# Adaptive layer-norm transformer layer with relative-position attention and gated experts

A Trainium2 kernel in raw Bass, and a series of changes to it. Each change is traced through the code, then its result is given.

The kernel runs eight batches of one layer: a modulated norm, 16-head attention with position terms, then nine expert blocks of which eight are weighted by a top-two gate. Each engine has its own queue, and counting semaphores order every hand-over, including hand-overs within the vector queue. For the scores, `qk` and `ends_qk` are each split into three bf16 parts in `part`; SP sends them through DRAM and stacks them into `q_rows` and `k_rows` for PE. While batch b is in its expert phase, the vector queue already prepares batch b + 1. Buffers are shared over time: `norm1` also serves as half of `pv_part`, `qk` as `ctx_rows`, and `ends_qk` lies inside `probs`.

## The inputs

The reference program's inputs, by name, type and shape:

~~~text
L0_attn_x: float32 [8, 512, 128]
L0_attn_Wq: float32 [128, 128]
L0_attn_bq: float32 [128]
L0_attn_Wk: float32 [128, 128]
L0_attn_bk: float32 [128]
L0_attn_Wv: float32 [128, 128]
L0_attn_bv: float32 [128]
L0_attn_Wo: float32 [128, 128]
L0_attn_bo: float32 [128]
L0_attn_Wpk: float32 [128, 128]
L0_attn_bpk: float32 [128]
L0_attn_Wpq: float32 [128, 128]
L0_attn_bpq: float32 [128]
L0_attn_rel_emb: float32 [128, 128]
L0_ffn_gate_w: float32 [8, 128]
L0_ffn_expert_gate: float32 [8, 352, 128]
L0_ffn_expert_up: float32 [8, 352, 128]
L0_ffn_expert_down: float32 [8, 128, 352]
L0_ffn_shared_gate: float32 [352, 128]
L0_ffn_shared_up: float32 [352, 128]
L0_ffn_shared_down: float32 [128, 352]
L0_c: float32 [8, 128]
L0_wmod: float32 [128, 768]
~~~

## The kernel

This version passes the check below. Parts that the changes do not touch are left out, as marked.

~~~python
import numpy as np
import concourse.bass as bass
from concourse import mybir
from contextlib import ExitStack
F32 = mybir.dt.float32
BF16 = mybir.dt.bfloat16
ALU = mybir.AluOpType
ACT = mybir.ActivationFunctionType
AX = mybir.AxisListType
B, T, C = 8, 512, 128
H, D = 16, 8
P = 128
NB = T // P
R = P // D
NA = P // R
SPAN = 64
E, F = 8, 352
NE = E + 1
FC = [(0, 128), (128, 128), (256, 96)]
NF = len(FC)
SCALE = float(1.0 / np.sqrt(np.float32(D * 3)))
EPS = 1e-5
EW = 256
WIN = 256
SLOTS = 4
QUAD = 4
CHUNKS = NB * H // QUAD
C2P_SLOTS = 4
HG = 4
SEL = P // NB
VW = H * (D + 1) + SEL - D - 1
CONST = 64
ROWS = CONST + 9
TAB_V = (-48, -112)
TAB_W = 176
CHAIN = 96
CHAIN_PREP = 9
def adaln_layer(nc, x, wq, wk, wv, wo, wpk, wpq, rel, rel_rev, cols, k_cols, bv, gate_w, w_gate, w_up,
                w_down, c, wmod, ident, place, own_head, own_quad, skew_mask, index,
                gather, out):
    ctx = ExitStack()
    with ctx:
        def sb(name, shape, dt=F32):
            return ctx.enter_context(nc.sbuf_tensor(name, shape, dt))
        def sem(name):
            return ctx.enter_context(nc.semaphore(name))
        parts_dram = nc.dram_tensor("parts", [3, P, 2, T], BF16, kind="Internal").ap()
        ends_dram = nc.dram_tensor("end_parts", [3, 2 * H, 2, T], BF16, kind="Internal").ap()
        skew_dram = nc.dram_tensor("c2p_windows", [H, NB, P, WIN], F32, kind="Internal")
        rows_dram = nc.dram_tensor("position_rows", [P, 2, EW], F32, kind="Internal")
        w_in = sb("w_in", [P, 6, P])
        cols_sb = sb("cols_sb", [P, 6])
        qcols = sb("qcols", [P, H])
        bv_sb = sb("bv_sb", [P, P])
        gw_sb = sb("gw_sb", [P, E])
        wg_sb = sb("wg_sb", [P, NE, F])
        wu_sb = sb("wu_sb", [P, NE, F])
        wd_sb = sb("wd_sb", [P, NE, NF, C])
        c_sb = sb("c_sb", [P, B])
        mod_in = sb("mod_in", [P, B])
        id_sb = sb("id_sb", [P, P])
        place_sb = sb("place_sb", [P, R])
        own_sb = sb("own_sb", [P, H])
        index_sb = sb("index_sb", [P, E])
        ones_c = sb("ones_c", [P, P])
        eps_sb = sb("eps_sb", [P, 1])
        own4_sb = sb("own4_sb", [P, QUAD])
        mask_sb = sb("mask_sb", [P, P])
        wx = sb("wx", [P, H, P])
        tab = [sb(f"tab{side}", [P, H, TAB_W]) for side in range(2)]
        pk_quad = sb("pk_quad", [P, QUAD, P])
        mods = sb("mods", [P, B, 6])
        mod_t = sb("mod_t", [P, B, 2])
        mod_cur = sb("mod_cur", [P, 6])
        mod_next = sb("mod_next", [P, 6])
        ends = sb("ends", [P, 2, 2 * H])
        x_in = sb("x_in", [P, T])
        norm1, hT = sb("norm1", [P, 2, T]), sb("hT", [P, T])
        xc1, rstd1 = norm1[:, 0, :], norm1[:, 1, :]
        xc2, rstd2, h2 = sb("xc2", [P, T]), sb("rstd2", [P, T]), sb("h2", [P, T])
        qk = sb("qk", [P, 2, T])
        part = [sb(f"part{i}", [P, 2, T], BF16) for i in range(3)]
        e_part = [p[0:2 * H, :, :] for p in part]
        q_rows = sb("q_rows", [ROWS, H, T], BF16)
        k_rows = [sb(f"k_rows{side}", [ROWS, H, T], BF16) for side in range(2)]
# ... lines 86 to 102 left out
        ctxT, y_sb, x_res = rstd2, xc2, h2
        pv_part = norm1[:, 0, :], norm1[:, 1, :], rstd2, xc2
        ctx_rows = qk
        probs_flat = probs[:, :, :, :, :].rearrange("p s i n k -> p (s i n k)")
        pT_flat = pT_sb[:, :, :].rearrange("p n q -> p (n q)")
        hid = probs_flat[:, 0:2 * NF * T].rearrange("p (u t) -> p u t", t=T)
        ends_qk = probs_flat[0:2 * H, 2 * NF * T:(2 * NF + 2) * T].rearrange("p (u t) -> p u t", t=T)
        sg = pT_flat[:, 0:2 * T].rearrange("p (u t) -> p u t", t=T)
        acc = pT_flat[:, 2 * T:2 * T + NB * C].rearrange("p (n c) -> p n c", n=NB)
        ext = probs_flat[:, 0:2 * EW].rearrange("p (i w) -> p i w", i=2)
        pos = probs_flat[:, 2 * EW:2 * EW + 2 * P].rearrange("p (i s) -> p i s", i=2)
        wm_sb = probs_flat[:, 6 * EW:6 * EW + 6 * P].rearrange("p (i n) -> p i n", i=6)
        rel_sb = pT_flat[:, 0:2 * P].rearrange("p (i n) -> p i n", i=2)
        ps = ctx.enter_context(nc.psum_tensor("ps", [P, 8, T], F32))
        S = ps[:, 0:4, :]
        PT0, XB, VB = 4, 6, 7
        loads, tabs, parts_out = sem("loads"), sem("tabs"), sem("parts_out")
        ones_rows, rows_set = sem("ones_rows"), sem("rows_set")
        consts = sem("consts")
        setup_pe, setup_dve, setup_act = sem("setup_pe"), sem("setup_dve"), sem("setup_act")
        rows_out = sem("rows_out")
        chain, chain_prep, chain_setup = sem("chain"), sem("chain_prep"), sem("chain_setup")
        x_loaded, res_loaded, stacked, stored = sem("x_loaded"), sem("res_loaded"), sem("stacked"), sem("stored")
        mean1, cent1, sq1s, var1, rstd1s, h1s = (sem(n) for n in ("mean1", "cent1", "sq1s", "var1", "rstd1s", "h1s"))
        mean2, cent2, sq2s, var2, rstd2s, h2s = (sem(n) for n in ("mean2", "cent2", "sq2s", "var2", "rstd2s", "h2s"))
        q_ps, k_ps, v_ps, eq_ps, ek_ps = (sem(n) for n in ("q_ps", "k_ps", "v_ps", "eq_ps", "ek_ps"))
        qk_done, v_done, eq_done, ek_done = (sem(n) for n in ("qk_done", "v_done", "eq_done", "ek_done"))
        qk_parts, e_parts = sem("qk_parts"), sem("e_parts")
        xk_ps, xk_done = sem("xk_ps"), sem("xk_done")
        raw_ps, c2p_done = sem("raw_ps"), sem("c2p_done")
        c2p_out = [sem(f"c2p_out{i}") for i in range(C2P_SLOTS)]
        win_in = [sem(f"win_in{i}") for i in range(SLOTS)]
        win_zero, zeroed = sem("win_zero"), sem("zeroed")
        s_ps, max_done, exp_done = sem("s_ps"), sem("max_done"), sem("exp_done")
        t_ps, t_dve, t_act, pv_ps, pv_copied = (sem(n) for n in ("t_ps", "t_dve", "t_act", "pv_ps", "pv_copied"))
        sum_ps, rows_copied, cq_ps, ctx_done = (sem(n) for n in ("sum_ps", "rows_copied", "cq_ps", "ctx_done"))
        ct_ps, ct_done, wo_ps, x1_done = (sem(n) for n in ("ct_ps", "ct_done", "wo_ps", "x1_done"))
        lg_ps, gate_in, gate_exp, comb_done = (sem(n) for n in ("lg_ps", "gate_in", "gate_exp", "comb_done"))
        gu_ps, silu_done, hid_done, dn_ps, acc_done = (sem(n) for n in ("gu_ps", "silu_done", "hid_done", "dn_ps", "acc_done"))
        at_ps, y_done = sem("at_ps"), sem("y_done")
        N_STACK = 30
        RAW_EXPERT = 4
        def raw_chunk(e, slot):
            return (e - RAW_EXPERT) * (NF + 1) + slot
        RAW_END = RAW_EXPERT + CHUNKS // (NF + 1)
        assert RAW_END <= NE
        def batches(eng, body):
            with eng.Fori(0, B - 1) as b:
                body(b, False)
            body(B - 1, True)
        block = ctx.enter_context(nc.Block())
        @block.sync
        def _(sp):
            for dst, src in ((rel_sb[:, 0, :], rel), (rel_sb[:, 1, :], rel_rev), (cols_sb[:, :], cols),
                             (w_in[:, 3, :], wpk), (w_in[:, 4, :], wpq), (c_sb[:, :], c),
                             (wm_sb[:, :, :].rearrange("p i n -> p (i n)"), wmod), (id_sb[:, :], ident),
# ... lines 159 to 166 left out
                             (wd_sb[0:F - 2 * P, :, 2, :], w_down[2 * P:F])):
                sp.dma_start(dst, src).then_inc(loads, 16)
            sp.dma_start(x_in[:, :], x[0, :, :]).then_inc(x_loaded, 16)
            sp.wait_ge(win_zero, 1)
# ... lines 171 to 175 left out
            for side in range(2):
                for h in range(H):
                    src = bass.AP(rows_dram, (h * D * 2 + side) * EW + 128 + TAB_V[side],
                                  [[2 * EW, D], [-1, R], [1, TAB_W]])
                    sp.dma_start(tab[side][:, h, :], src).then_inc(tabs, 16)
            def load_window(h):
                sp.dma_start(win[:, h % SLOTS, :, :], skew_dram.ap()[h].rearrange("n p w -> p n w")).then_inc(win_in[h % SLOTS], 16)
            def prepare(n):
                waits = n + 1, n * (16 * N_STACK), n * (H * NB), n * 96 + 48, n * 96 + 96
                c2p_waits = [n * (16 * CHUNKS // C2P_SLOTS) + 16 * k for k in (1, CHUNKS // C2P_SLOTS)]
                counts = [n * CHUNKS + c + 1 for c in range(CHUNKS)]
                for value in list(waits) + c2p_waits + counts:
                    if not isinstance(value, int):
                        sp.compute_val(value)
                n1, n_stacked, n_heads, n_qk, n_ends = waits
                sp.wait_ge(qk_parts, n1)
                sp.wait_ge(stacked, n_stacked)
                for i in range(3):
                    sp.dma_start(parts_dram[i], part[i][:, :, :]).then_inc(parts_out, 16)
                sp.wait_ge(parts_out, n_qk)
                sp.wait_ge(s_ps, n_heads)
                for j, (iq, ik) in enumerate(((0, 0), (0, 1), (1, 0), (1, 1), (0, 2), (2, 0))):
                    for rows, src in ((q_rows, parts_dram[iq, :, 0, :]), (k_rows[0], parts_dram[ik, :, 1, :]),
                                      (k_rows[1], parts_dram[ik, :, 1, :])):
                        sp.dma_start(rows[D * j:D * j + D, :, :],
                                     src.rearrange("(h d) t -> d h t", d=D)).then_inc(stacked, 16)
                sp.wait_ge(e_parts, n1)
                for i in range(3):
                    sp.dma_start(ends_dram[i], e_part[i]).then_inc(parts_out, 16)
                if isinstance(n, int):
                    sp.wait_ge(zeroed, 16 * H)
                for c in range(CHUNKS):
# ... lines 208 to 212 left out
                    if c == 0:
                        sp.wait_ge(parts_out, n_ends)
                    if c < 3:
                        for side in range(2):
# ... lines 217 to 225 left out
                for k in range(C2P_SLOTS):
                    sp.wait_ge(c2p_out[k], c2p_waits[1])
            sp.wait_ge(rows_set, 1)
            prepare(0)
            sp.dma_start(x_res[:, :], x[0, :, :]).then_inc(res_loaded, 16)
            def body(b, last):
                n_stored = b * 16 + 16
                if not last:
                    sp.compute_val(n_stored)
                for h in range(SLOTS, H):
                    sp.wait_ge(max_done, b * H + h - SLOTS + 1)
                    load_window(h)
                if not last:
                    sp.wait_ge(cent1, b + 1)
                    sp.dma_start(x_in[:, :], x[bass.ds(b + 1, 1), :, :].rearrange("a p n -> p (a n)")).then_inc(x_loaded, 16)
                    prepare(b + 1)
                sp.wait_ge(y_done, b + 1)
                sp.dma_start(out[bass.ds(b, 1), :, :].rearrange("a p n -> p (a n)"), y_sb[:, :]).then_inc(stored, 16)
                if not last:
                    sp.wait_ge(stored, n_stored)
                    sp.dma_start(x_res[:, :], x[bass.ds(b + 1, 1), :, :].rearrange("a p n -> p (a n)")).then_inc(res_loaded, 16)
# ... lines 247 to 249 left out
        def _(pe):
            def mm(o, l, r_, start=True, stop=True):
                return pe.matmul(o, l, r_, start=start, stop=stop)
# ... lines 253 to 260 left out
            def expand_k(hn, bank):
                mm(ps[:, bank, :], wx[:, hn, :], hT[:, :]).then_inc(xk_ps, 1)
            def prep_mean(n):
                pe.wait_ge(x_loaded, n * 16 + 16)
                mm(ps[:, VB, :], ones_c[:, :], x_in[:, :]).then_inc(mean1, 1)
            def prep_var(n):
                pe.wait_ge(sq1s, n + 1)
                mm(ps[:, XB, :], ones_c[:, :], rstd1).then_inc(var1, 1)
            def prep_qk(n):
                pe.wait_ge(h1s, n + 1)
                mm(ps[:, XB, :], w_in[:, 0, :], hT[:, :]).then_inc(q_ps, 1)
                mm(ps[:, VB, :], w_in[:, 1, :], hT[:, :]).then_inc(k_ps, 1)
            def prep_v_ends(n):
                pe.wait_ge(qk_done, n + 1)
                for t in range(NB):
                    last = mm(ps[:, XB, t * P:(t + 1) * P], hT[:, t * P:(t + 1) * P], w_in[:, 2, :])
                last.then_inc(v_ps, 1)
                mm(ps[0:2 * H, VB, :], ends[:, 0, :], qk[:, 0, :]).then_inc(eq_ps, 1)
            def prep_ends_k(n):
                pe.wait_ge(v_done, n + 1)
                mm(ps[0:2 * H, XB, :], ends[:, 1, :], qk[:, 1, :]).then_inc(ek_ps, 1)
            def prep_expand(n):
                pe.wait_ge(eq_done, n + 1)
                expand_k(0, VB)
            def prep_raw(n, c):
                g, i = divmod(c, NB)
                if c == 0:
                    pe.wait_ge(ek_done, n + 1)
                elif c == 1:
                    pe.wait_ge(xk_done, n * H + 1)
                else:
                    pe.wait_ge(c2p_done, n * CHUNKS + c - 1)
                rows = slice(QUAD * D * g, QUAD * D * (g + 1))
                mm(ps[:, XB + c % 2, :], qk[rows, 0, i * P:(i + 1) * P],
                   pk_quad[rows, :, :].rearrange("p h s -> p (h s)")).then_inc(raw_ps, 1)
# ... lines 296 to 308 left out
                    def base(i, start, stop, keys=(0, P), side=None):
                        j = (i + n) % NB
                        side = side if side is not None else int(j > i)
                        return mm(Sn[:, i, keys[0]:keys[1]], q_rows[:, h, i * P:(i + 1) * P],
                                  k_rows[side][:, h, j * P + keys[0]:j * P + keys[1]], start, stop)
# ... lines 314 to 338 left out
            def transpose_probs(b, h, i):
                pe.wait_ge(exp_done, b * (H * NB) + h * NB + i + 1)
                if i >= 2:
                    pe.wait_ge(t_dve, b * (2 * H) + 2 * h + i - 1)
                elif h > 0:
                    pe.wait_ge(t_act, b * (2 * H) + 2 * (h - 1) + i + 1)
                for n in range(NB):
                    j = (i + n) % NB
                    last = pe.transpose(ps[:, PT0 + i % 2, j * P:(j + 1) * P], probs[:, h % 2, i, n, :], id_sb[:, :])
                last.then_inc(t_ps, 1)
            def times_v(b, h):
                pe.wait_ge(t_dve, b * (2 * H) + 2 * h + 2)
                pe.wait_ge(t_act, b * (2 * H) + 2 * h + 2)
                for j in range(NB):
                    last = mm(ps[SEL * j:SEL * (j + 1), VB, :], v_sb[:, j, (D + 1) * h:(D + 1) * h + SEL], pT_sb[:, j, :])
                last.then_inc(pv_ps, 1)
            def sum_blocks(b, g):
                if g > 0:
                    pe.wait_ge(ctx_done, b * (H // HG) + g)
                for h in range(HG):
                    last = mm(ps[SEL * h:SEL * (h + 1), XB, :], gather_sb[:, :], pv_part[h][:, :])
                last.then_inc(sum_ps, 1)
            def transpose_context(b, g):
                pe.wait_ge(rows_copied, b * (H // HG) + g + 1)
                for i in range(NB):
                    last = pe.transpose(ps[:, XB, i * P:(i + 1) * P], ctx_rows[:, g % 2, i * P:(i + 1) * P], id_sb[:, :])
                last.then_inc(cq_ps, 1)
# ... lines 366 to 407 left out
                def up(e):
                    for f, (f0, fn) in enumerate(FC):
                        u = e * NF + f
                        if u >= 2:
                            pe.wait_ge(hid_done, b * (NE * NF) + u - 1)
                        if not last_batch and RAW_EXPERT <= e < RAW_END:
                            prep_raw(b + 1, raw_chunk(e, f))
                        mm(ps[0:fn, u % 2, :], wg_sb[:, e, f0:f0 + fn], h2[:, :])
                        mm(ps[0:fn, 2 + u % 2, :], wu_sb[:, e, f0:f0 + fn], h2[:, :]).then_inc(gu_ps, 1)
                def down(e):
                    pe.wait_ge(hid_done, b * (NE * NF) + (e + 1) * NF)
                    if e >= 2:
                        pe.wait_ge(acc_done, b * NE + e - 1)
                    if e == 0:
                        pe.wait_ge(gate_in, b + 1)
                    for t in range(NB):
                        for f, (f0, fn) in enumerate(FC):
                            last = mm(ps[:, PT0 + e % 2, t * C:(t + 1) * C], hid[0:fn, (e % 2) * NF + f, t * P:(t + 1) * P],
                                      wd_sb[0:fn, e, f, :], f == 0, f == NF - 1)
                    last.then_inc(dn_ps, 1)
# ... lines 428 to 447 left out
        def _(act):
# ... lines 449 to 451 left out
            def square(n, cent, sq, xc, rstd):
                act.wait_ge(cent, n + 1)
                act.activation(rstd, xc, ACT.Square).then_inc(sq, 1)
            def log_var(n, var, done, rstd, bank):
                act.wait_ge(var, n + 1)
                act.activation(rstd, ps[:, bank, :], ACT.Ln, bias=eps_sb[:, 0:1]).then_inc(done, 1)
            def exp_half(n, done, rstd):
                act.wait_ge(done, n * 2 + 1)
                act.activation(rstd, rstd, ACT.Exp, scale=-0.5).then_inc(done, 1)
# ... lines 461 to 463 left out
            def copy_probs(b, h, i):
                act.wait_ge(t_ps, b * (H * NB) + h * NB + i + 1)
                act.activation(pT_sb[:, :, i * P:(i + 1) * P], ps[:, PT0 + i % 2, :].rearrange("p (n q) -> p n q", n=NB),
                               ACT.Copy).then_inc(t_act, 1)
            def body(b, last_batch):
                for h in range(H + 2):
                    if h >= 2:
                        if (h - 2) % HG >= 2:
                            act.wait_ge(res_loaded, b * 16 + 16)
                        act.wait_ge(pv_ps, b * H + h - 1)
                        act.activation(pv_part[(h - 2) % HG][:, :], ps[:, VB, :], ACT.Copy).then_inc(pv_copied, 1)
                    if h < H:
                        act.wait_ge(max_done, b * H + h + 1)
                        for i in range(NB):
                            act.activation(probs[:, h % 2, i, :, :], S[:, :, i * P:(i + 1) * P], ACT.Exp,
                                           bias=neg_max[:, h % 2, i:i + 1]).then_inc(exp_done, 1)
                    if 1 <= h <= H:
                        copy_probs(b, h - 1, 2)
                        copy_probs(b, h - 1, 3)
                    if h >= HG and h % HG == 1:
                        g = h // HG - 1
                        act.wait_ge(sum_ps, b * (H // HG) + g + 1)
                        act.activation(ctx_rows[:, g % 2, :], ps[:, XB, :], ACT.Copy).then_inc(rows_copied, 1)
                if not last_batch:
                    square(b + 1, cent1, sq1s, xc1, rstd1)
                    log_var(b + 1, var1, rstd1s, rstd1, XB)
                square(b, cent2, sq2s, xc2[:, :], rstd2[:, :])
                log_var(b, var2, rstd2s, rstd2[:, :], PT0 + 1)
                exp_half(b, rstd2s, rstd2[:, :])
                if not last_batch:
                    exp_half(b + 1, rstd1s, rstd1)
                act.wait_ge(gate_in, b + 1)
                act.activation(gp[:, :, :], gl[:, :, :], ACT.Exp).then_inc(gate_exp, 1)
                def silu(e):
                    for f, (f0, fn) in enumerate(FC):
                        u = e * NF + f
                        act.wait_ge(gu_ps, b * (NE * NF) + u + 1)
                        if u >= 2:
                            act.wait_ge(hid_done, b * (NE * NF) + u - 1)
                        act.activation(sg[0:fn, u % 2, :], ps[0:fn, u % 2, :], ACT.Silu).then_inc(silu_done, 1)
                silu(0)
                for e in range(NE):
                    if e + 1 < NE:
                        silu(e + 1)
            batches(act, body)
        @block.gpsimd
        def _(pool):
            for rows in [q_rows] + k_rows:
                pool.memset(rows[:, :, :], 0.0).then_inc(ones_rows, 1)
            pool.wait_ge(ones_rows, 3)
            pool.memset(q_rows[CONST:ROWS, :, :], 1.0)
            pool.memset(k_rows[0][CONST:CONST + 3, :, :], 1.0)
            pool.memset(k_rows[1][CONST:CONST + 6, :, :], 1.0).then_inc(ones_rows, 1)
            pool.wait_ge(ones_rows, 4)
            pool.memset(k_rows[1][CONST:CONST + 3, :, :], 0.0).then_inc(rows_set, 1)
        @block.vector
        def _(dve):
            dve.memset(ones_c[:, :], 1.0 / C)
            dve.memset(v_sb[:, :, :], 1.0)
            dve.memset(win[:, :, :, :], 0.0).then_inc(win_zero, 1)
            dve.memset(eps_sb[:, :], EPS).then_inc(consts, 1)
            dve.wait_ge(loads, 16 * 26)
            dve.tensor_copy(wx[:, :, :].rearrange("p h (d r) -> p (h d) r", r=R),
                            w_in[:, 1, :].unsqueeze(2).to_broadcast([P, P, R])).then_inc(consts, 1)
            done = [0]
            def link(ins):
                done[0] += 1
                ins.then_inc(chain_setup, 1)
                dve.wait_ge(chain_setup, done[0])
            dve.wait_ge(setup_pe, 1)
            link(dve.tensor_copy(mods[:, :, :].rearrange("p b i -> p i b"),
                                 ps[:, 0, 0:6 * B].rearrange("p (i b) -> p i b", i=6)))
            for i in (1, 4):
                link(dve.tensor_scalar(mods[:, :, i], mods[:, :, i], 1.0, None, ALU.add))
            for i in (2, 5):
                g = mods[:, :, i]
                link(dve.tensor_scalar(mod_t[:, :, 0], g, 0.0, 2.0, ALU.is_ge, ALU.mult))
                link(dve.tensor_scalar(mod_t[:, :, 0], mod_t[:, :, 0], 1.0, None, ALU.subtract))
                link(dve.scalar_tensor_tensor(mod_t[:, :, 1], g, -1.0, g, ALU.mult, ALU.max))
                link(dve.tensor_scalar(mod_t[:, :, 1], mod_t[:, :, 1], 0.25, None, ALU.max))
                link(dve.tensor_tensor(g, mod_t[:, :, 0], mod_t[:, :, 1], ALU.mult))
            link(dve.tensor_copy(mod_next[:, :], mods[:, 0, :]))
            dve.wait_ge(setup_pe, 3)
# ... lines 547 to 549 left out
            for k, scale in enumerate((1.0, SCALE)):
                for side in range(2):
                    dve.tensor_scalar(ends[:, k, side * H:(side + 1) * H], own_sb[:, :], end[k][side], scale,
                                      ALU.mult, ALU.mult)
            lead = EW // 2 - SPAN + 1
            for side in range(2):
                row = ext[:, side, :]
                link(dve.tensor_scalar(row[:, lead:lead + P], pos[:, 1, :], end[1][side], None, ALU.subtract))
                dve.tensor_copy(row[:, 0:lead], row[:, lead:lead + 1].to_broadcast([P, lead])).then_inc(setup_dve, 1)
                dve.tensor_copy(row[:, lead + P:EW], row[:, lead + P - 1:lead + P].to_broadcast([P, EW - lead - P])).then_inc(setup_dve, 1)
            link(dve.tensor_copy(mod_t[:, 0, 0:1], end[0][1]))
            link(dve.tensor_scalar(pos[:, 0, :], pos[:, 0, :], mod_t[:, 0, 0:1], None, ALU.subtract))
            for j in range(QUAD):
                dve.tensor_scalar(pk_quad[:, j, :], pos[:, 0, :], own4_sb[:, j:j + 1], None, ALU.mult).then_inc(setup_dve, 1)
            pchain = [0]
            def step(ins, n):
                pchain[0] += 1
                ins.then_inc(chain_prep, 1)
                dve.wait_ge(chain_prep, n * CHAIN_PREP + pchain[0])
            def prep_centre(n):
                pchain[0] = 0
                dve.wait_ge(mean1, n + 1)
                dve.tensor_tensor(xc1, x_in[:, :], ps[:, VB, :], ALU.subtract).then_inc(cent1, 1)
            def prep_norm(n):
                dve.wait_ge(rstd1s, n * 2 + 2)
                step(dve.tensor_tensor(xc1, xc1, rstd1, ALU.mult), n)
                dve.tensor_scalar(hT[:, :], xc1, mod_next[:, 1:2], mod_next[:, 0:1], ALU.mult, ALU.add).then_inc(h1s, 1)
            def split(parts, src, rest, n, waits, done_sem):
                dve.wait_ge(parts_out, waits)
                for i in range(3):
                    ins = dve.tensor_copy(parts[i], src if i == 0 else rest)
                    if i == 2:
                        ins.then_inc(done_sem, 1)
                        return
                    step(ins, n)
                    step(dve.tensor_tensor(rest, src if i == 0 else rest, parts[i], ALU.subtract), n)
            def prep_qk(n):
                dve.wait_ge(q_ps, n + 1)
                dve.tensor_scalar(qk[:, 0, :], ps[:, XB, :], cols_sb[:, 0:1], SCALE, ALU.add, ALU.mult)
                dve.wait_ge(k_ps, n + 1)
                dve.tensor_scalar(qk[:, 1, :], ps[:, VB, :], cols_sb[:, 1:2], None, ALU.add).then_inc(qk_done, 1)
            def prep_v_ends(n):
                dve.wait_ge(v_ps, n + 1)
                dve.tensor_tensor(v_heads[:, :, :, 0:D],
                                  ps[:, XB, :].rearrange("p (n h d) -> p n h d", n=NB, h=H),
                                  bv_sb[:, :].rearrange("p (h d) -> p h d", h=H).unsqueeze(1).to_broadcast([P, NB, H, D]),
                                  ALU.add).then_inc(v_done, 1)
                dve.wait_ge(eq_ps, n + 1)
                dve.tensor_copy(ends_qk[:, 0, :], ps[0:2 * H, VB, :]).then_inc(eq_done, 1)
            def prep_ends_k(n):
                dve.wait_ge(ek_ps, n + 1)
                dve.tensor_copy(ends_qk[:, 1, :], ps[0:2 * H, XB, :]).then_inc(ek_done, 1)
            def prep_split_qk(n):
                dve.wait_ge(h1s, n + 1)
                dve.wait_ge(qk_done, n + 1)
                split([p[:, :, :] for p in part], qk[:, :, :], norm1[:, :, :], n, n * 96, qk_parts)
            def prep_split_ends(n):
                dve.wait_ge(eq_done, n + 1)
                dve.wait_ge(ek_done, n + 1)
                split(e_part, ends_qk, ends_qk, n, n * 96 + 48, e_parts)
            place_b = place_sb[:, :].unsqueeze(1).to_broadcast([P, T // R, R])
            def expand_k(n, h, bank):
                dve.wait_ge(xk_ps, n * H + h + 1)
                dve.scalar_tensor_tensor(k_exp[:, :].rearrange("p (a r) -> p a r", r=R),
                                         ps[:, bank, :].rearrange("p (a r) -> p a r", r=R), qcols[:, h:h + 1],
                                         place_b, ALU.add, ALU.mult).then_inc(xk_done, 1)
            def make_c2p(n, c):
                dve.wait_ge(raw_ps, n * CHUNKS + c + 1)
                if not isinstance(n, int) or c >= C2P_SLOTS:
                    dve.wait_ge(c2p_out[c % C2P_SLOTS], n * (16 * CHUNKS // C2P_SLOTS) + (c // C2P_SLOTS) * 16)
                for j in range(QUAD):
                    row = ps[:, XB + c % 2, j * P:(j + 1) * P]
                    last = dve.scalar_tensor_tensor(c2p[:, c % C2P_SLOTS, j, :], mask_sb[:, :], row[:, 0:1], row,
                                                    ALU.mult, ALU.add)
                last.then_inc(c2p_done, 1)
            prep_centre(0)
            prep_norm(0)
            prep_qk(0)
            prep_split_qk(0)
            prep_v_ends(0)
            prep_ends_k(0)
            expand_k(0, 0, VB)
            prep_split_ends(0)
            assert pchain[0] == 9, pchain
            for c in range(CHUNKS):
                make_c2p(0, c)
            def body(b, last_batch):
                count = [0]
                def link(ins):
                    count[0] += 1
                    ins.then_inc(chain, 1)
                    dve.wait_ge(chain, b * CHAIN + count[0])
                link(dve.tensor_copy(mod_cur[:, :], mods[:, bass.ds(b, 1), :].rearrange("p a i -> p (a i)")))
                def head_max(h):
                    w = win[:, h % SLOTS, :, :]
                    dve.wait_ge(win_in[h % SLOTS], b * (16 * H // SLOTS) + 16 * (h // SLOTS) + 16)
                    for m, n in enumerate((2, 1, 3, 0)):
                        dve.wait_ge(s_ps, b * (H * NB) + h * NB + m + 1)
                        Sn = S[:, n, :].rearrange("p (i k) -> p i k", i=NB)
                        if n == 1:
                            link(dve.tensor_tensor(Sn[:, 0:NB - 1, 0:SPAN], Sn[:, 0:NB - 1, 0:SPAN], w[:, 0:NB - 1, SPAN + P:WIN], ALU.add))
                        elif n == 3:
                            link(dve.tensor_tensor(Sn[:, 1:NB, SPAN:P], Sn[:, 1:NB, SPAN:P], w[:, 1:NB, 0:SPAN], ALU.add))
                        elif n == 0:
                            link(dve.tensor_tensor(Sn, Sn, w[:, :, SPAN:SPAN + P], ALU.add))
                        ins = dve.tensor_reduce(mx[:, n, :], Sn, AX.X, ALU.max)
                    link(ins)
                    dve.tensor_reduce(neg_max[:, h % 2, :], mx[:, :, :].rearrange("p n i -> p i n"), AX.X, ALU.max,
                                      negate=True).then_inc(max_done, 1)
                def copy_probs(h, i):
                    dve.wait_ge(t_ps, b * (H * NB) + h * NB + i + 1)
                    dve.tensor_copy(pT_sb[:, :, i * P:(i + 1) * P],
                                    ps[:, PT0 + i % 2, :].rearrange("p (n q) -> p n q", n=NB)).then_inc(t_dve, 1)
                def context(g):
                    dve.wait_ge(cq_ps, b * (H // HG) + g + 1)
                    v = ps[:, XB, :].rearrange("p (i h d) -> p i h d", i=NB, h=HG)
                    link(dve.reciprocal(rsum[:, :, :], v[:, :, :, D]))
                    dve.tensor_tensor(ctx_sb[:, :, g * HG * D:(g + 1) * HG * D].rearrange("p i (h d) -> p i h d", h=HG),
                                      v[:, :, :, 0:D], rsum[:, :, :].unsqueeze(3).to_broadcast([P, NB, HG, D]),
                                      ALU.mult).then_inc(ctx_done, 1)
                for h in range(H + 1):
                    if h < H:
# ... lines 672 to 680 left out
                n = b + 1
                if not last_batch:
                    link(dve.tensor_copy(mod_next[:, :], mods[:, bass.ds(b + 1, 1), :].rearrange("p a i -> p (a i)")))
                    prep_centre(n)
                dve.wait_ge(ct_ps, b + 1)
                dve.tensor_copy(ctxT[:, :], ps[:, PT0, :]).then_inc(ct_done, 1)
                dve.wait_ge(wo_ps, b + 1)
                link(dve.tensor_scalar(x1[:, :], ps[:, PT0 + 1, :], cols_sb[:, 4:5], mod_cur[:, 2:3], ALU.add, ALU.mult))
                dve.wait_ge(res_loaded, b * 16 + 16)
                dve.tensor_tensor(x1[:, :], x1[:, :], x_res[:, :], ALU.add).then_inc(x1_done, 1)
                dve.wait_ge(x1_done, b + 1)
                dve.wait_ge(mean2, b + 1)
                dve.tensor_tensor(xc2[:, :], x1[:, :], ps[:, PT0, :], ALU.subtract).then_inc(cent2, 1)
                dve.wait_ge(rstd2s, b * 2 + 2)
                link(dve.tensor_tensor(xc2[:, :], xc2[:, :], rstd2[:, :], ALU.mult))
                dve.tensor_scalar(h2[:, :], xc2[:, :], mod_cur[:, 4:5], mod_cur[:, 3:4], ALU.mult, ALU.add).then_inc(h2s, 1)
                if not last_batch:
                    prep_norm(n)
                def hidden(e, chunks=range(NF)):
                    for f in chunks:
                        fn = FC[f][1]
                        u = e * NF + f
                        if not last_batch and RAW_EXPERT <= e < RAW_END:
                            make_c2p(n, raw_chunk(e, f))
                        dve.wait_ge(silu_done, b * (NE * NF) + u + 1)
                        if e >= 2:
                            dve.wait_ge(dn_ps, b * NE + e - 1)
                        dve.tensor_tensor(hid[0:fn, (e % 2) * NF + f, :], sg[0:fn, u % 2, :], ps[0:fn, 2 + u % 2, :],
                                          ALU.mult).then_inc(hid_done, 1)
                    if not last_batch and RAW_EXPERT <= e < RAW_END:
                        make_c2p(n, raw_chunk(e, NF))
                def add_expert(e):
# ... lines 713 to 715 left out
                    for t in range(NB):
                        src = ps[:, PT0 + e % 2, t * C:(t + 1) * C]
                        if e == 0:
                            last = dve.tensor_scalar(acc[:, t, :], src, comb[:, t, 0:1], None, ALU.mult)
                        elif e < E:
                            last = dve.scalar_tensor_tensor(acc[:, t, :], src, comb[:, t, e:e + 1], acc[:, t, :], ALU.mult, ALU.add)
                    if e == E:
                        last = dve.tensor_tensor(acc[:, :, :], acc[:, :, :], ps[:, PT0 + e % 2, :].rearrange("p (t c) -> p t c", t=NB), ALU.add)
                    last.then_inc(acc_done, 1)
                def wide_(a):
                    return a.unsqueeze(2).to_broadcast([P, NB, E])
                idx = index_sb[:, :].unsqueeze(1).to_broadcast([P, NB, E])
                dve.wait_ge(lg_ps, b + 1)
                link(dve.tensor_copy(g1[:, :, :], ps[:, PT0, 0:NB * E].rearrange("p (n e) -> p n e", e=E)))
                link(dve.tensor_reduce(gs[:, 0, :], g1[:, :, :], AX.X, ALU.max))
                dve.tensor_tensor(gl[:, :, :], g1[:, :, :], wide_(gs[:, 0, :]), ALU.subtract).then_inc(gate_in, 1)
                hidden(0, [0])
                dve.wait_ge(gate_exp, b + 1)
                link(dve.tensor_reduce(gs[:, 1, :], gp[:, :, :], AX.X, ALU.add))
                link(dve.reciprocal(gs[:, 2, :], gs[:, 1, :]))
                link(dve.tensor_tensor(g1[:, :, :], gp[:, :, :], wide_(gs[:, 2, :]), ALU.mult))
                for oh, top in ((oh1, 3), (oh2, 4)):
                    link(dve.tensor_reduce(gs[:, top, :], g1[:, :, :], AX.X, ALU.max))
                    link(dve.tensor_tensor(g2[:, :, :], g1[:, :, :], wide_(gs[:, top, :]), ALU.is_equal))
                    link(dve.tensor_tensor(g2[:, :, :], g2[:, :, :], idx, ALU.mult))
                    link(dve.tensor_reduce(gs[:, 5, :], g2[:, :, :], AX.X, ALU.min))
                    link(dve.tensor_tensor(oh[:, :, :], idx, wide_(gs[:, 5, :]), ALU.is_equal))
                    hidden(0, [top - 2])
                    if top == 3:
                        link(dve.scalar_tensor_tensor(g1[:, :, :], oh[:, :, :], -2.0, g1[:, :, :], ALU.mult, ALU.add))
                link(dve.tensor_tensor(gs[:, 6, :], gs[:, 3, :], gs[:, 4, :], ALU.add))
                link(dve.tensor_scalar(gs[:, 6, :], gs[:, 6, :], 1e-20, None, ALU.add))
                link(dve.reciprocal(gs[:, 7, :], gs[:, 6, :]))
                for oh, top in ((oh1, 3), (oh2, 4)):
                    link(dve.tensor_tensor(gs[:, top, :], gs[:, top, :], gs[:, 7, :], ALU.mult))
                    link(dve.tensor_tensor(oh[:, :, :], oh[:, :, :], wide_(gs[:, top, :]), ALU.mult))
                link(dve.tensor_tensor(comb[:, :, 0:E], oh1[:, :, :], oh2[:, :, :], ALU.add))
                after = {}
                if not last_batch:
                    def ends_and_expand(n):
                        prep_ends_k(n)
                        expand_k(n, 0, VB)
                    after = {0: prep_v_ends, 1: ends_and_expand, 2: prep_split_ends}
                if not last_batch:
                    prep_qk(n)
                    prep_split_qk(n)
                for e in range(NE):
                    if e + 1 < NE:
                        hidden(e + 1)
                    add_expert(e)
                    if e in after:
                        after[e](n)
                dve.wait_ge(at_ps, b + 1)
                dve.scalar_tensor_tensor(y_sb[:, :], ps[:, PT0 + 1, :], mod_cur[:, 5:6], x1[:, :], ALU.mult, ALU.add).then_inc(y_done, 1)
                dve.wait_ge(y_done, b + 1)
                assert count[0] == CHAIN - last_batch, count
            batches(dve, body)
def shape_constants():
    r = np.arange(P)
    return {
        "ident": np.eye(P, dtype=np.float32),
        "place": ((r % R)[:, None] == np.arange(R)[None, :]).astype(np.float32) * np.float32(SCALE),
        "own_head": ((r // D)[:, None] == np.arange(H)[None, :]).astype(np.float32),
        "own_quad": ((r // D % QUAD)[:, None] == np.arange(QUAD)[None, :]).astype(np.float32),
        "skew_mask": -(r[:, None] + r[None, :] < P).astype(np.float32),
        "index": np.arange(E, dtype=np.float32) - E,
        "gather": ((r % SEL)[:, None] == np.arange(SEL)[None, :]).astype(np.float32),
    }
def kernel(**inputs):
    import numpy as _np
    import concourse.bacc as _bacc
    from concourse.bass_utils import run_bass_kernel_spmd as _run
    a = {k: _np.asarray(v) for k, v in inputs.items()}
    at = {k[8:]: v for k, v in a.items() if k.startswith("L0_attn_")}
# ... lines 790 to 807 left out
    ins = [nc.dram_tensor("in_" + k, v.shape, F32, kind="ExternalInput").ap() for k, v in arrays.items()]
    out = nc.dram_tensor("out", [B, C, T], F32, kind="ExternalOutput").ap()
    adaln_layer(nc, *ins, out)
    r = _run(nc, [{"in_" + k: v for k, v in arrays.items()}], core_ids=[0])
    return _np.ascontiguousarray(r.results[0]["out"].transpose(0, 2, 1))
~~~

## The check

Each version is built for the chip and then run in the instruction-level simulator with its race detector on. The run must end, and the outputs must be finite and agree with the reference within bounds. A version can fail by a data race (a PSUM bank conflict among them), a semaphore race, a deadlock, NaN or inf, wrong values, a read of memory that it has not written, or a refusal by the build. The simulator fills memory that was never written with NaN and refuses most reads of bytes that still belong to an earlier tile.

## Change 1, to the kernel above

This one passes the check and is taken as given; a later change starts from it.

~~~diff
--- before.py
+++ after.py
@@ -121,7 +121,7 @@
         consts = sem("consts")
         setup_pe, setup_dve, setup_act = sem("setup_pe"), sem("setup_dve"), sem("setup_act")
         rows_out = sem("rows_out")
-        chain, chain_prep, chain_setup = sem("chain"), sem("chain_prep"), sem("chain_setup")
+        chain, chain_prep, chain_setup, split_chain = (sem(n) for n in ("chain", "chain_prep", "chain_setup", "split_chain"))
         x_loaded, res_loaded, stacked, stored = sem("x_loaded"), sem("res_loaded"), sem("stacked"), sem("stored")
         mean1, cent1, sq1s, var1, rstd1s, h1s = (sem(n) for n in ("mean1", "cent1", "sq1s", "var1", "rstd1s", "h1s"))
         mean2, cent2, sq2s, var2, rstd2s, h2s = (sem(n) for n in ("mean2", "cent2", "sq2s", "var2", "rstd2s", "h2s"))
~~~

## Change 2, on top of change 1

~~~diff
--- before.py
+++ after.py
@@ -34,7 +34,7 @@
 TAB_V = (-48, -112)
 TAB_W = 176
 CHAIN = 96
-CHAIN_PREP = 9
+CHAIN_PREP = 1
 def adaln_layer(nc, x, wq, wk, wv, wo, wpk, wpq, rel, rel_rev, cols, k_cols, bv, gate_w, w_gate, w_up,
                 w_down, c, wmod, ident, place, own_head, own_quad, skew_mask, index,
                 gather, out):
@@ -64,6 +64,7 @@
         index_sb = sb("index_sb", [P, E])
         ones_c = sb("ones_c", [P, P])
         eps_sb = sb("eps_sb", [P, 1])
+        one_sb = sb("one_sb", [P, 1])
         own4_sb = sb("own4_sb", [P, QUAD])
         mask_sb = sb("mask_sb", [P, P])
         wx = sb("wx", [P, H, P])
@@ -508,6 +509,7 @@
             batches(act, body)
         @block.gpsimd
         def _(pool):
+            pool.memset(one_sb[:, :], 1.0)
             for rows in [q_rows] + k_rows:
                 pool.memset(rows[:, :, :], 0.0).then_inc(ones_rows, 1)
             pool.wait_ge(ones_rows, 3)
@@ -516,6 +518,33 @@
             pool.memset(k_rows[1][CONST:CONST + 6, :, :], 1.0).then_inc(ones_rows, 1)
             pool.wait_ge(ones_rows, 4)
             pool.memset(k_rows[1][CONST:CONST + 3, :, :], 0.0).then_inc(rows_set, 1)
+            one_b = one_sb[:, :].unsqueeze(2).to_broadcast([P, 2, T])
+            def split(parts, src, rest, n, before, done_sem):
+                for i in range(3):
+                    value = src if i == 0 else rest
+                    ins = pool.tensor_tensor(parts[i], value, one_b[0:value.shape[0]], ALU.mult)
+                    if i == 2:
+                        ins.then_inc(done_sem, 1)
+                        pool.wait_ge(done_sem, n + 1)
+                        return
+                    ins.then_inc(split_chain, 1)
+                    pool.wait_ge(split_chain, n * 8 + before + 2 * i + 1)
+                    pool.tensor_tensor(rest, value, parts[i], ALU.subtract).then_inc(split_chain, 1)
+                    pool.wait_ge(split_chain, n * 8 + before + 2 * i + 2)
+            def split_batch(n):
+                pool.wait_ge(h1s, n + 1)
+                pool.wait_ge(qk_done, n + 1)
+                if not isinstance(n, int):
+                    pool.wait_ge(parts_out, n * 96)
+                split([p[:, :, :] for p in part], qk[:, :, :], norm1[:, :, :], n, 0, qk_parts)
+                pool.wait_ge(eq_done, n + 1)
+                pool.wait_ge(ek_done, n + 1)
+                pool.wait_ge(parts_out, n * 96 + 48)
+                split(e_part, ends_qk, ends_qk, n, 4, e_parts)
+            pool.wait_ge(rows_set, 1)
+            split_batch(0)
+            with pool.Fori(1, B) as n:
+                split_batch(n)
         @block.vector
         def _(dve):
             dve.memset(ones_c[:, :], 1.0 / C)
@@ -574,15 +603,6 @@
                 dve.wait_ge(rstd1s, n * 2 + 2)
                 step(dve.tensor_tensor(xc1, xc1, rstd1, ALU.mult), n)
                 dve.tensor_scalar(hT[:, :], xc1, mod_next[:, 1:2], mod_next[:, 0:1], ALU.mult, ALU.add).then_inc(h1s, 1)
-            def split(parts, src, rest, n, waits, done_sem):
-                dve.wait_ge(parts_out, waits)
-                for i in range(3):
-                    ins = dve.tensor_copy(parts[i], src if i == 0 else rest)
-                    if i == 2:
-                        ins.then_inc(done_sem, 1)
-                        return
-                    step(ins, n)
-                    step(dve.tensor_tensor(rest, src if i == 0 else rest, parts[i], ALU.subtract), n)
             def prep_qk(n):
                 dve.wait_ge(q_ps, n + 1)
                 dve.tensor_scalar(qk[:, 0, :], ps[:, XB, :], cols_sb[:, 0:1], SCALE, ALU.add, ALU.mult)
@@ -625,12 +645,10 @@
             prep_centre(0)
             prep_norm(0)
             prep_qk(0)
-            prep_split_qk(0)
             prep_v_ends(0)
             prep_ends_k(0)
             expand_k(0, 0, VB)
-            prep_split_ends(0)
-            assert pchain[0] == 9, pchain
+            assert pchain[0] == CHAIN_PREP, pchain
             for c in range(CHUNKS):
                 make_c2p(0, c)
             def body(b, last_batch):
@@ -755,10 +773,9 @@
                     def ends_and_expand(n):
                         prep_ends_k(n)
                         expand_k(n, 0, VB)
-                    after = {0: prep_v_ends, 1: ends_and_expand, 2: prep_split_ends}
+                    after = {0: prep_v_ends, 1: ends_and_expand}
                 if not last_batch:
                     prep_qk(n)
-                    prep_split_qk(n)
                 for e in range(NE):
                     if e + 1 < NE:
                         hidden(e + 1)
~~~

The change moves both three-part splits from the vector queue to gpsimd, where a multiply by `one_sb` replaces each copy, and sets `CHAIN_PREP` to 1. Two things are to be checked: whether the `one_sb` memset is complete before the first `tensor_tensor` reads `one_b`, and whether gpsimd's accesses to `norm1`, `qk`, `ends_qk` and `part` are ordered against every other engine's accesses to those bytes.

`pool.memset(one_sb[:, :], 1.0)` opens the gpsimd queue without an increment. The last memset raises `rows_set`, and `pool.wait_ge(rows_set, 1)` stands before `split_batch(0)`. The Trainium skill's page "GPSIMD Engine Reference" has an instruction complete only when all eight cores are done, each core finishing its share of one before the next. That wait therefore covers `one_sb`.

DVE's writes of `norm1`, `qk` and `ends_qk` come first through `h1s`, `qk_done`, `eq_done` and `ek_done` at `n + 1`. `part` is rewritten only at `parts_out` of `n * 96` or `n * 96 + 48`, when SP's three reads are done. Each split adds 4 to `split_chain`, 8 a batch, as its targets assume.

ACT refills these bytes as `pv_part`, `ctx_rows` and `probs` behind the batch's score matmuls. Of the `N_STACK` 30 DMAs, SP issues 18 behind `qk_parts` and 12 behind `e_parts`. The printed kernel passes the race detector, so its matmuls follow those unchanged DMAs. DVE keeps one `step` a batch, equal to `CHAIN_PREP`.

Verdict: it passes the check.

Result: the version passed the check.

## Change 3, on top of change 2

~~~diff
--- before.py
+++ after.py
@@ -64,7 +64,6 @@
         index_sb = sb("index_sb", [P, E])
         ones_c = sb("ones_c", [P, P])
         eps_sb = sb("eps_sb", [P, 1])
-        one_sb = sb("one_sb", [P, 1])
         own4_sb = sb("own4_sb", [P, QUAD])
         mask_sb = sb("mask_sb", [P, P])
         wx = sb("wx", [P, H, P])
@@ -509,7 +508,6 @@
             batches(act, body)
         @block.gpsimd
         def _(pool):
-            pool.memset(one_sb[:, :], 1.0)
             for rows in [q_rows] + k_rows:
                 pool.memset(rows[:, :, :], 0.0).then_inc(ones_rows, 1)
             pool.wait_ge(ones_rows, 3)
@@ -518,18 +516,15 @@
             pool.memset(k_rows[1][CONST:CONST + 6, :, :], 1.0).then_inc(ones_rows, 1)
             pool.wait_ge(ones_rows, 4)
             pool.memset(k_rows[1][CONST:CONST + 3, :, :], 0.0).then_inc(rows_set, 1)
-            one_b = one_sb[:, :].unsqueeze(2).to_broadcast([P, 2, T])
             def split(parts, src, rest, n, before, done_sem):
                 for i in range(3):
-                    value = src if i == 0 else rest
-                    ins = pool.tensor_tensor(parts[i], value, one_b[0:value.shape[0]], ALU.mult)
+                    ins = pool.tensor_copy(parts[i], src if i == 0 else rest)
                     if i == 2:
                         ins.then_inc(done_sem, 1)
-                        pool.wait_ge(done_sem, n + 1)
                         return
                     ins.then_inc(split_chain, 1)
                     pool.wait_ge(split_chain, n * 8 + before + 2 * i + 1)
-                    pool.tensor_tensor(rest, value, parts[i], ALU.subtract).then_inc(split_chain, 1)
+                    pool.tensor_tensor(rest, src if i == 0 else rest, parts[i], ALU.subtract).then_inc(split_chain, 1)
                     pool.wait_ge(split_chain, n * 8 + before + 2 * i + 2)
             def split_batch(n):
                 pool.wait_ge(h1s, n + 1)
@@ -619,14 +614,6 @@
             def prep_ends_k(n):
                 dve.wait_ge(ek_ps, n + 1)
                 dve.tensor_copy(ends_qk[:, 1, :], ps[0:2 * H, XB, :]).then_inc(ek_done, 1)
-            def prep_split_qk(n):
-                dve.wait_ge(h1s, n + 1)
-                dve.wait_ge(qk_done, n + 1)
-                split([p[:, :, :] for p in part], qk[:, :, :], norm1[:, :, :], n, n * 96, qk_parts)
-            def prep_split_ends(n):
-                dve.wait_ge(eq_done, n + 1)
-                dve.wait_ge(ek_done, n + 1)
-                split(e_part, ends_qk, ends_qk, n, n * 96 + 48, e_parts)
             place_b = place_sb[:, :].unsqueeze(1).to_broadcast([P, T // R, R])
             def expand_k(n, h, bank):
                 dve.wait_ge(xk_ps, n * H + h + 1)
~~~

The change makes gpsimd's `split` use `tensor_copy` without `one_sb`, drops its closing wait on `done_sem`, and deletes two vector helper functions. Two things are to be checked: whether the waits on `parts_out` order each split's last copy before gpsimd next writes `part` or `norm1`, and whether the `split_chain` targets still match the increments made in every batch.

The first split's last copy reads `norm1`, writes `part[2]` and raises `qk_parts`. SP passes `sp.wait_ge(qk_parts, n1)` before its three DMAs out of `part`, which add 48 to `parts_out`. It waits for that sum before it sends the `e_part` DMAs, so 48 cannot be a mixture. gpsimd needs `n * 96 + 48` before the second split writes `e_part`. The second split's last copy raises `e_parts`, SP's next three DMAs add another 48, and the following batch waits for that total of 96 per batch. Both last copies are complete before gpsimd writes `part` or `norm1` again. `pool.wait_ge(rows_set, 1)` closes the memsets ahead of batch 0.

On `split_chain`, a call makes two counted copies and two counted subtracts. With `before` 0 and 4, the targets are 1 to 8 above `n * 8`, reaching 64 in batch 7. The third copy counts only on `done_sem`.

The deleted helpers called a `split` that the vector block lacked in the passing version it starts from, so nothing called them.

Verdict: it passes the check.

Result: the version passed the check.

## Change 4, on top of change 2

~~~diff
--- before.py
+++ after.py
@@ -525,7 +525,6 @@
                     ins = pool.tensor_tensor(parts[i], value, one_b[0:value.shape[0]], ALU.mult)
                     if i == 2:
                         ins.then_inc(done_sem, 1)
-                        pool.wait_ge(done_sem, n + 1)
                         return
                     ins.then_inc(split_chain, 1)
                     pool.wait_ge(split_chain, n * 8 + before + 2 * i + 1)
@@ -619,14 +618,6 @@
             def prep_ends_k(n):
                 dve.wait_ge(ek_ps, n + 1)
                 dve.tensor_copy(ends_qk[:, 1, :], ps[0:2 * H, XB, :]).then_inc(ek_done, 1)
-            def prep_split_qk(n):
-                dve.wait_ge(h1s, n + 1)
-                dve.wait_ge(qk_done, n + 1)
-                split([p[:, :, :] for p in part], qk[:, :, :], norm1[:, :, :], n, n * 96, qk_parts)
-            def prep_split_ends(n):
-                dve.wait_ge(eq_done, n + 1)
-                dve.wait_ge(ek_done, n + 1)
-                split(e_part, ends_qk, ends_qk, n, n * 96 + 48, e_parts)
             place_b = place_sb[:, :].unsqueeze(1).to_broadcast([P, T // R, R])
             def expand_k(n, h, bank):
                 dve.wait_ge(xk_ps, n * H + h + 1)
~~~

The change removes the wait on `done_sem` after the last multiply of gpsimd's `split` and deletes `prep_split_qk` and `prep_split_ends` from the vector block. Two things are to be checked: whether the waits on `parts_out` order that last multiply before gpsimd's later writes to `part` and `norm1`, and whether the `one_sb` memset is ordered before every read of `one_b`.

`done_sem` is `qk_parts` for the first split, and its last multiply raises it after reading `norm1` and writing `part[2]`. SP's `sp.wait_ge(qk_parts, n1)` precedes the three DMAs that bring `parts_out` to `n * 96 + 48`. gpsimd waits for that value before the second split touches `e_part`, so the multiply is complete by then. The second split's last multiply raises `e_parts`. SP sends the `e_part` DMAs only behind it, and they bring `parts_out` to `(n + 1) * 96`. The next batch's wait for that value stands before its first write of `part` and its first subtract into `norm1`.

The `one_sb` memset is first in the gpsimd queue, and the last memset raises `rows_set`. The Trainium skill's page "GPSIMD Engine Reference" counts an instruction complete once all eight cores are done, and a core finishes its share of one before the next. `pool.wait_ge(rows_set, 1)` therefore puts the memset before all six reads of `one_b` in batch 0, and before every later batch.

`split_chain` still gains 8 a batch, matching `n * 8`.

Verdict: it passes the check.

Result: the version passed the check.
